# A change to a kernel

A Trainium2 kernel in raw Bass. Each change is traced through the code before it is run; then its result is given, and at the end why.

## The inputs

From the reference program:

~~~python
kernel_name = 'mk_xattn_ffn_d1_seqx_r8_7d802f'
~~~

The reference program's inputs, by name, type and shape:

~~~text
x: float32 [8, 56, 128]
ctx_768: float32 [8, 1500, 96]
L0_xattn_Wq: float32 [128, 512]
L0_xattn_Wk: float32 [96, 512]
L0_xattn_Wv: float32 [96, 512]
L0_xattn_Wout: float32 [512, 128]
L0_xattn_bout: float32 [128]
L0_ffn_clip_x: float32 [1]
L0_ffn_clip_down: float32 [1]
L0_ffn_w_gate: float32 [352, 128]
L0_ffn_w_up: float32 [352, 128]
L0_ffn_w_down: float32 [128, 352]
~~~

## The kernel

This version passes the check below. Parts that the changes do not touch are left out, as marked.

~~~python
import concourse.bass as bass
from concourse import mybir
from contextlib import ExitStack
F32 = mybir.dt.float32
F32R = mybir.dt.float32r
BF16 = mybir.dt.bfloat16
I8 = mybir.dt.int8
ACT = mybir.ActivationFunctionType
ALU = mybir.AluOpType
AX = mybir.AxisListType
B, S, D = 8, 56, 128
M, C = 1500, 96
H, DH = 8, 64
F = 352
KT = 125
T = M // KT
HQ = H * S
G = 4
GQ = HQ // G
MC = 500
NM = M // MC
CHUNKS = G * NM
PAIRS = B // 2
TOK = 2 * S
ALLTOK = B * S
LAG = 3
LO_POOL = tuple(range(0, T, 2))
LO_DVE = tuple(range(1, T, 2))
HALF_T = T // 2
THIRD_T = T // 3
FIRST_CHUNK_PLAN = (0, 0, 1, 0, 1, 2, 2, 2, 2, 2)
FULL_HEADS = 2
LOOP_QUERIES = ((4, 5), (6,), (7,))
HP = H // 2
RING = 4
SCALE = DH ** -0.5
EPS = 1e-5
QMAX = 127.0
CTX_ROWS = (slice(0, 112), slice(112, KT))
PACKED = [(g, j) for g in range(2) for j in range(3)]
HALVES = [slice(0, ALLTOK // 2), slice(ALLTOK // 2, ALLTOK)]
FT = [(0, 128), (128, 128), (256, 96)]
def chunks_at(b, t):
    if t >= T - 2:
        return [(b + 2, t - (T - 2))] if b + 2 < B else []
    if b + 1 >= B:
        return []
    if b == 0:
        return [(1, c) for c in range(sum(FIRST_CHUNK_PLAN[:t]), sum(FIRST_CHUNK_PLAN[:t + 1]))]
    if b == B - 2:
        return [(b + 1, c) for c in ((2, 3) if t == 0 else (t + 3,) if t + 3 < CHUNKS else ())]
    return [(b + 1, t + 2)]
def lo_before(n, tiles):
    return len(tiles) * (n // T) + sum(t < n % T for t in tiles)
def program(nc, x_d, ctxT_d, ctx_d, wqkT_d, wvT_d, wout_d, misc_d, wg_d, wu_d, wd_d, out_d):
    stack = ExitStack()
    with stack:
        def sb(name, shape, dt=F32):
            return stack.enter_context(nc.sbuf_tensor(name, shape, dt))
        def ps(name, cols=512, dt=F32):
            return stack.enter_context(nc.psum_tensor(name, [128, cols], dt))
        def sem(name):
            return stack.enter_context(nc.semaphore(name))
# ... lines 64 to 86 left out
        stats2, mv2 = sb("stats2", [TOK, 6]), sb("mv2", [TOK, 2])
        veps2, rstd2, nt2 = sb("veps2", [TOK, 1]), sb("rstd2", [TOK, 1]), sb("nt2", [TOK, 1])
        late_stats, late_mv = sb("late_stats", [TOK, 6]), sb("late_mv", [TOK, 2])
        shift2 = sb("shift2", [TOK, 1])
        late_veps, late_rstd, late_nt = sb("late_veps", [TOK, 1]), sb("late_rstd", [TOK, 1]), sb("late_nt", [TOK, 1])
        late_x, late_max = sb("late_x", [TOK, D]), sb("late_max", [TOK, 1])
        q_hi = sb("q_hi", [C + 1, B, HQ], F32R)
# ... lines 94 to 102 left out
        e_full = sb("e_full", [KT, RING, HQ])
# ... lines 104 to 130 left out
        hs = sb("hs", [128, 3])
        h8 = sb("h8", [128, 3, ALLTOK], I8)
        hq = sb("hq", [128, 3, ALLTOK], BF16)
        x1T, y = sb("x1T", [D, ALLTOK]), sb("y", [D, ALLTOK])
        warm = sb("warm", [1, 2])
        filler = sb("filler", [128, 1], BF16)
        q_full = [buf[0:C, j, TOK:ALLTOK] for buf in (silu, hh) for j in range(3)]
        p_sw = ps("p_sw", 2 * 512)
        p_m = ps("p_m", NM * 512)
        p_n = ps("p_n", NM * 512)
        p_s = [p_sw[:, 512 * i:512 * i + 512] for i in range(2)]
        p_mb = [p_m[:, 512 * i:512 * i + 512] for i in range(NM)]
        p_nb = [p_n[:, 512 * i:512 * i + 512] for i in range(NM)]
        p_o, p_x = p_nb[0:2], p_nb[2]
        q_banks = [p_s[1], p_s[0], p_mb[0], p_mb[1], p_o[1], p_mb[2], p_mb[1], p_o[1]]
        qk_banks = [p_s, p_nb[0:2], p_s, p_s]
        first_q = [bank[0:C, 2 * TOK * k:2 * TOK * (k + 1)] for bank in (p_x, p_s[1]) for k in range(2)]
        g0_banks = [p_x, p_o[1]]
        g_banks = [None, p_x, p_s[1]]
        u0_banks = [p_mb[0], p_s[0]]
        u2_banks = [p_mb[2], p_o[0]]
        u_banks = p_mb
        xh_banks = [p_o[0], p_s[1]]
        y_banks = [p_o[0], p_o[1]]
        names = """
            x0_loaded x_loaded vo_loaded misc_loaded ffn_loaded filler_made warm_made ident_made consts_made ones_made minus_made minus_copied
            ln_step ln0_step pow_made xn_made xn3_made xnT_made xnT_copied wqk_made wqk_copied wvo_made wvo_copied clip_exp clip_step
            first_q_made first_q_hi_made first_q_full_made ctxT0_hi_made ctxT0_rest_made ctxT1_hi_made first_ctxT_lo_made first_ctx_hi_made
            first_q_lo_made first_max_made xn0_made shift_made xb_made q_made q_hi_made q_full_made q_lo_made last_q_lo_made row_made ctxT_hi_made ctxT_lo_made ctx_hi_made ctx_lo_made
            max_scored chunk_max_made max_made scored exp_made lo_made lo_dve_made pv_done norm_step attn_made last_attn_made
            projected x1_made x1_kept ln2_step veps2_made pow2_made x_centred xh_made inverted inv_second inv_third late_x_made last_centred shift2_made late_projected late_kept late_step late_veps_made late_pow late_xh_made
            w_step w_quantised sig_spread wT_made wT_copied
            xhT_made x1T_made x1T_copied xmax3_step xmax_step xmax_spread xscale_made x8_made x_quantised
            gate_made up_made up2_made silu_made h_made last_h_made h_step hmax_ready hmax_spread hs_made
            h8_made h1_quantised h_quantised y_made y_step out_stored""".split()
        sems = {n: sem(n) for n in names}
        s = type("Sems", (), sems)
# ... lines 168 to 173 left out
        block = stack.enter_context(nc.Block())
        def pair0(tile, heads):
            return tile[0:C, 0:2, heads.start * S:heads.stop * S].rearrange("p b (h i) -> p h b i", i=S)
        def by_batch(bank):
            return bank.rearrange("p (h b i) -> p h b i", b=2, i=S)
        def key_piece(k):
            return slice(k * MC, (k + 1) * MC)
        def wait_ctxT_hi(eng, b, k):
            if b == 0 and k == 0:
                eng.wait_ge(s.ctxT0_hi_made, 1)
            elif b == 0:
                eng.wait_ge(s.ctxT0_rest_made, k)
            elif b == 1:
                eng.wait_ge(s.ctxT1_hi_made, k + 1)
            else:
                eng.wait_ge(s.ctxT_hi_made, NM * (b - 2) + k + 1)
        def wait_ctxT_lo(eng, b):
            if b == 0:
                eng.wait_ge(s.first_ctxT_lo_made, NM)
            else:
                eng.wait_ge(s.ctxT_lo_made, NM * b)
        def wait_ctxT_in(eng, b):
            if b % 2:
                eng.wait_ge(ctxT_loaded[1], 16 * (b // 2 + 1))
            else:
                eng.wait_ge(ctxT_loaded[0], 16 * (b // 2))
        @block.sync
        def _(sp):
            def load_ctxT(b):
                sp.dma_start(ctxT_in[b % 2][:, :], ctxT_d[b, :, :]).then_inc(ctxT_loaded[b % 2], 16)
            def load_ctx(b):
                for rows in CTX_ROWS:
                    sp.dma_start(ctx_in[b % 2][rows, :, :].rearrange("k t c -> k (t c)"), ctx_d[b, rows, :])\
                        .then_inc(ctx_loaded[b % 2], 16)
            def move_max(b, g):
                sp.wait_ge(s.max_made, G * (b - 1) + g + 1)
                sp.dma_start(q_hi[C:C + 1, b, g * GQ:(g + 1) * GQ].bitcast(F32),
                             maxima[b % 2][:, g:g + 1]).then_inc(max_moved[b % 2], 16)
# ... lines 212 to 247 left out
            sp.wait_ge(s.y_step, 2)
            sp.dma_start(out_d[:, HALVES[0]], y[:, HALVES[0]]).then_inc(s.out_stored, 16)
            sp.wait_ge(s.out_stored, 32)
        @block.gpsimd
        def _(pool):
# ... lines 253 to 270 left out
            pool.wait_ge(s.pow_made, 2)
            three = slice(1, PAIRS)
            pool.tensor_tensor(nt[:, three], rstd[:, three], rstd[:, three], ALU.mult).then_inc(s.pow_made, 1)
            pool.wait_ge(s.pow_made, 3)
            pool.tensor_tensor(nt[:, three], nt[:, three], veps[:, three], ALU.mult).then_inc(s.pow_made, 1)
            pool.wait_ge(s.pow_made, 4)
            pool.tensor_scalar(nt[:, three], nt[:, three], 3.0, None, ALU.subtract).then_inc(s.pow_made, 1)
            pool.wait_ge(s.pow_made, 5)
            pool.tensor_tensor(rstd[:, three], nt[:, three], rstd[:, three], ALU.mult).then_inc(s.pow_made, 1)
            pool.wait_ge(s.pow_made, 6)
            pool.tensor_tensor(nt[:, three], minus_mean[:, three], rstd[:, three], ALU.mult).then_inc(s.shift_made, 1)
            pool.wait_ge(s.shift_made, 1)
            pool.tensor_scalar(xn[:, 3, :], x_in[:, 3, :], mv[:, 3, 0:1], rstd[:, 3:4], ALU.subtract, ALU.mult).then_inc(s.xn3_made, 1)
            pool.wait_ge(s.ctxT0_hi_made, 1)
            pool.wait_ge(s.ctxT0_rest_made, 2)
            for k in range(NM):
                pool.tensor_tensor(ctxT_lo[0][:, key_piece(k)], ctxT_in[0][:, key_piece(k)], ctxT_hi[0][0:C, key_piece(k)],
                                   ALU.subtract).then_inc(s.first_ctxT_lo_made, 1)
            pool.wait_ge(s.first_q_full_made, 3)
            def split_first_q_lo(b):
                pool.tensor_tensor(q_lo[:, b, :], e_full[0:C, b, :], q_hi[0:C, b, :], ALU.subtract)\
                    .then_inc(s.first_q_lo_made, 1)
                pool.wait_ge(s.first_q_lo_made, b + 1)
            split_first_q_lo(0)
            pool.wait_ge(ctx_loaded[0], 32)
            pool.tensor_copy(ctx_hi[0][:, :, 0:C], ctx_in[0][:, :, :]).then_inc(s.first_ctx_hi_made, 1)
            pool.wait_ge(s.first_ctx_hi_made, 1)
            def split_q_lo(h):
                pool.wait_ge(s.q_full_made, h + 1)
                pool.tensor_tensor(q_lo[:, 2:B, h * S:(h + 1) * S],
                                   q_full[h].rearrange("p (b i) -> p b i", i=S),
                                   q_hi[0:C, 2:B, h * S:(h + 1) * S], ALU.subtract).then_inc(s.q_lo_made, 1)
                pool.wait_ge(s.q_lo_made, h + 1)
            def split_ctxT_lo(b, k):
                wait_ctxT_hi(pool, b, k)
                if k == 0 and b >= 2:
                    pool.wait_ge(s.scored, T * (b - 1))
                pool.tensor_tensor(ctxT_lo[b % 2][:, key_piece(k)], ctxT_in[b % 2][:, key_piece(k)],
                                   ctxT_hi[b % 3][0:C, key_piece(k)], ALU.subtract).then_inc(s.ctxT_lo_made, 1)
                pool.wait_ge(s.ctxT_lo_made, NM * (b - 1) + k + 1)
            def split_ctx_lo(b, k):
                if b:
                    pool.wait_ge(s.ctx_hi_made, 2 * (b - 1) + (1 if k == 0 else 2))
                if k == 0 and b >= 2:
                    pool.wait_ge(s.pv_done, T * (b - 1))
                tiles = slice(k * THIRD_T, (k + 1) * THIRD_T)
                pool.tensor_tensor(ctx_lo[b % 2][:, tiles, :], ctx_in[b % 2][:, tiles, :], ctx_hi[b % 2][:, tiles, 0:C],
                                   ALU.subtract).then_inc(s.ctx_lo_made, 1)
                pool.wait_ge(s.ctx_lo_made, 3 * b + k + 1)
# ... lines 320 to 380 left out
            pool.wait_ge(s.up2_made, 1)
            pool.tensor_tensor(hh[0:96, 2, HALVES[1]], silu[0:96, 2, HALVES[1]], up2[:, HALVES[1]], ALU.mult)\
                .then_inc(s.last_h_made, 1)
        @block.scalar
        def _(act):
# ... lines 386 to 388 left out
            def copy_wqk(j, banks):
                act.wait_ge(s.wqk_made, j + 1)
                act.activation(wqk[:, :, j, :], banks[:, 0:1024].rearrange("d (k c) -> d k c", k=2)[:, :, 0:C], ACT.Copy)\
                    .then_inc(s.wqk_copied, 1)
            def split_first_q(g):
                act.wait_ge(s.first_q_made, g + 1)
                heads = slice(2 * g, 2 * g + 2)
                act.activation(pair0(q_hi, heads), by_batch(first_q[g]), ACT.Copy).then_inc(s.first_q_hi_made, 1)
                act.activation(pair0(e_full, heads), by_batch(first_q[g]), ACT.Copy).then_inc(s.first_q_full_made, 1)
            copy_wqk(0, p_sw)
            act.wait_ge(s.xnT_made, 1)
            act.activation(xnT[:, 0:TOK], p_mb[2][:, 0:TOK], ACT.Copy, scale=-0.5).then_inc(s.xnT_copied, 1)
            split_first_q(0)
            copy_wqk(1, p_n)
            def normalised(p):
                act.activation(xn[:, p, :], x_in[:, p, :], ACT.Identity, bias=nt[:, p:p + 1], scale=rstd[:, p:p + 1])\
                    .then_inc(s.xn_made, 1)
            split_first_q(1)
            act.wait_ge(s.wqk_made, 3)
            act.activation(wqk[:, :, 2:HP, :].rearrange("d k j c -> d k (j c)"),
                           p_sw[:, 0:1024].rearrange("d (k c) -> d k c", k=2)[:, :, 0:2 * C], ACT.Copy).then_inc(s.wqk_copied, 1)
            act.wait_ge(s.shift_made, 1)
            normalised(1)
            normalised(2)
            act.wait_ge(s.first_q_made, G)
            for g in range(2, G):
                act.activation(pair0(q_hi, slice(2 * g, 2 * g + 2)), by_batch(first_q[g]), ACT.Copy).then_inc(s.first_q_hi_made, 1)
            act.wait_ge(s.xnT_made, 2)
            act.activation(xnT[:, TOK:ALLTOK], p_s[0][:, 0:ALLTOK - TOK], ACT.Copy, scale=-0.5).then_inc(s.xnT_copied, 1)
            act.activation(pair0(e_full, slice(4, H)), by_batch(p_s[1][0:C, 0:HQ]), ACT.Copy).then_inc(s.first_q_full_made, 1)
            def row_copy():
                act.wait_ge(s.row_made, 1)
                act.activation(q_hi[C:C + 1, 0, 2 * GQ:HQ], p_mb[2][C:C + 1, 2 * GQ:HQ], ACT.Copy).then_inc(max_moved[0], 32)
            def split_q(h):
                q_psum = q_banks[h][0:C, TOK:ALLTOK]
                act.wait_ge(s.q_made, h + 1)
                act.activation(q_hi[0:C, 2:B, h * S:(h + 1) * S], q_psum.rearrange("p (b i) -> p b i", i=S), ACT.Copy)\
                    .then_inc(s.q_hi_made, 1)
                if h < FULL_HEADS:
                    act.activation(q_full[h], q_psum, ACT.Copy).then_inc(s.q_full_made, 1)
            def ctxT1_hi(k):
                if k == 0:
                    wait_ctxT_in(act, 1)
                act.activation(ctxT_hi[1][0:C, key_piece(k)], ctxT_in[1][:, key_piece(k)], ACT.Copy)\
                    .then_inc(s.ctxT1_hi_made, 1)
            ctxT1_hi(0)
# ... lines 435 to 439 left out
            def split_ctxT_hi(b, k):
                if k == 0:
                    wait_ctxT_in(act, b)
                    if b >= 3:
                        act.wait_ge(s.scored, T * (b - 2))
                act.activation(ctxT_hi[b % 3][0:C, key_piece(k)], ctxT_in[b % 2][:, key_piece(k)], ACT.Copy)\
                    .then_inc(s.ctxT_hi_made, 1)
            def split_ctx_hi(b, k):
                if k == 0:
                    act.wait_ge(ctx_loaded[b % 2], 32 * (b // 2 + 1))
                    if b >= 2:
                        act.wait_ge(s.pv_done, T * (b - 1))
                tiles = slice(k * HALF_T, (k + 1) * HALF_T)
                act.activation(ctx_hi[b % 2][:, tiles, 0:C], ctx_in[b % 2][:, tiles, :], ACT.Copy)\
                    .then_inc(s.ctx_hi_made, 1)
            for n in range(T * B):
# ... lines 456 to 460 left out
                if b == 2 and t in (1, 2, 5):
                    j = t // 2
                    act.activation(wvo[C:128, :, j, :], wvo[32 * j:32 * j + 32, :, 3, :], ACT.Copy).then_inc(s.wvo_copied, 1)
                if b == 1 and t == 2:
                    act.wait_ge(s.misc_loaded, 16)
# ... lines 466 to 474 left out
                else:
                    if b == 1 and t == 11:
                        act.wait_ge(s.wvo_made, 1)
                        for par, bank in enumerate((p_o[0], p_x)):
                            act.activation(wvo[0:C, :, par::2, :], bank[0:C, 0:HP * D].rearrange("p (g j c) -> p g j c", g=2, c=D),
                                           ACT.Copy).then_inc(s.wvo_copied, 1)
                    if n == LO_DVE[0]:
                        act.wait_ge(s.first_max_made, G)
# ... lines 483 to 499 left out
            for k in range(2):
                blocks = slice(k * (HQ // 64), (k + 1) * (HQ // 64))
                act.wait_ge(s.inverted, k + 1)
                act.activation(inv_t[32:64, blocks], inv_t[0:32, blocks], ACT.Copy).then_inc(s.inv_second, 1)
            act.wait_ge(s.late_projected, 1)
            act.activation(x1[:, PAIRS - 2, :], p_o[0][0:TOK, 0:D], ACT.Copy).then_inc(s.late_kept, 1)
            act.activation(warm[:, :], sig127[0:1, :], ACT.Silu)
            act.wait_ge(s.shift2_made, 1)
            act.activation(x1_now[:, :], p_x[0:TOK, 0:D], ACT.Identity, bias=shift2[:, :], scale=0.5)\
                .then_inc(s.last_centred, 1)
            for k, dst in enumerate((wgT[:, :], wuT[:, :], wdT[:, :, :])):
                src = p_mb[k].bitcast(BF16)
                if k == 2:
                    act.wait_ge(s.late_x_made, 1)
                    act.wait_ge(s.late_pow, 3)
                    act.activation(xh[:, PAIRS - 2, :], late_x[:, :], ACT.Copy, scale=late_rstd[:, :]).then_inc(s.late_xh_made, 1)
                act.wait_ge(s.wT_made, k + 1)
                if k < 2:
                    act.activation(dst, src[:, 0:F], ACT.Copy).then_inc(s.wT_copied, 1)
                else:
                    act.activation(dst[:, 0:2, :], src[:, 0:2 * D].rearrange("p (f n) -> p f n", n=D), ACT.Copy)
                    act.activation(dst[0:96, 2, :], src[0:96, 2 * D:3 * D], ACT.Copy).then_inc(s.wT_copied, 1)
            act.wait_ge(s.x1T_made, 1)
            act.activation(x1T[:, :], p_s[0][:, 0:ALLTOK], ACT.Copy).then_inc(s.x1T_copied, 1)
            act.wait_ge(s.xmax_step, 5)
            others = HALVES[1]
            act.activation(x8[:, others], xh_banks[1][:, others], ACT.Copy, scale=xs[:, 2:3]).then_inc(s.x8_made, 1)
            act.wait_ge(s.xscale_made, 1)
            for k, cols in enumerate(HALVES):
# ... lines 529 to 540 left out
            act.wait_ge(s.hs_made, 1)
            act.activation(h8[:, 1, :], hh[:, 1, 0:ALLTOK], ACT.Copy, scale=hs[:, 2:3]).then_inc(s.h8_made, 1)
            act.wait_ge(s.h8_made, 1)
            for cols in HALVES:
                act.activation(hq[:, 1, cols], h8[:, 1, cols], ACT.Copy).then_inc(s.h1_quantised, 1)
            act.wait_ge(s.y_step, 3)
            act.dma_start(out_d[:, HALVES[1]], y[:, HALVES[1]]).then_inc(s.out_stored, 16)
        @block.vector
        def _(dve):
# ... lines 550 to 557 left out
            dve.wait_ge(s.ln0_step, 2)
            dve.tensor_scalar(veps[:, 0:1], mv[:, 0, 1:2], EPS, None, ALU.add).then_inc(s.ln0_step, 1)
            dve.wait_ge(s.x_loaded, 16)
            for p in range(1, PAIRS):
# ... lines 562 to 578 left out
            dve.tensor_scalar(minus_mean[:, 1:PAIRS], mv[:, 1:PAIRS, 0], -1.0, None, ALU.mult)
            dve.tensor_scalar(veps[:, 1:PAIRS], mv[:, 1:PAIRS, 1], EPS, None, ALU.add).then_inc(s.ln_step, 1)
            dve.wait_ge(first_ctxT_loaded[0], 16)
            dve.tensor_copy(ctxT_hi[0][0:C, key_piece(0)], ctxT_in[0][:, key_piece(0)]).then_inc(s.ctxT0_hi_made, 1)
# ... lines 583 to 585 left out
            def first_max(g):
                dve.wait_ge(s.max_scored, NM * (g + 1))
                banks = (p_m, p_n)[g % 2][0:GQ, :].rearrange("p (k c) -> p k c", k=NM)
                dve.reduce_max(maxima[0][:, g:g + 1], banks[:, :, 0:MC], AX.XY).then_inc(s.first_max_made, 1)
            def split_q_lo(h):
                dve.wait_ge(s.q_hi_made, h + 1)
                heads_q = slice(h * S, (h + 1) * S)
                dve.tensor_tensor(q_lo[:, 2:B, heads_q],
                                  q_banks[h][0:C, TOK:ALLTOK].rearrange("p (b i) -> p b i", i=S),
                                  q_hi[0:C, 2:B, heads_q], ALU.subtract).then_inc(s.last_q_lo_made, 1)
            def chunk(b, c):
                dve.wait_ge(s.max_scored, CHUNKS * b + c + 1)
                dve.reduce_max(chunk_max[:, c // NM, c % NM:c % NM + 1], p_mb[c % NM][0:GQ, 0:MC], AX.X)\
                    .then_inc(s.chunk_max_made, 1)
            def group(b, g):
                dve.wait_ge(s.chunk_max_made, CHUNKS * (b - 1) + NM * g + NM)
                dve.reduce_max(maxima[b % 2][:, g:g + 1], chunk_max[:, g, :], AX.X).then_inc(s.max_made, 1)
            for g in range(G):
                first_max(g)
            def e_lo_from_psum(n):
                k = n % RING
                dve.wait_ge(s.exp_made, 2 * n + 2)
                dve.tensor_tensor(e_lo[:, k, :], p_x[0:KT, 0:HQ], e_hi[:, k, :], ALU.subtract).then_inc(s.lo_dve_made, 1)
            def normalise(b, par, step):
                done = 5 * b
                if step == 0:
                    dve.wait_ge(s.pv_done, T * b + T)
                    dve.transpose(den_t[:, :], p_o[par][C:128, 0:HQ]).then_inc(s.norm_step, 1)
                elif step == 1:
                    dve.wait_ge(s.norm_step, done + 1)
# ... lines 616 to 641 left out
                def columns(k, cols, blocks, heads):
                    dve.transpose(den_t[:, cols], p_o[1][C:128, cols]).then_inc(step[k], 1)
                def invert(k, cols, blocks, heads):
                    dve.wait_ge(step[k], 1)
                    dve.reciprocal(inv_t[0:32, blocks], den_t[:, cols].rearrange("p (k j) -> p k j", j=32)[:, :, 0])\
                        .then_inc(s.inverted, 1)
                def rows(k, cols, blocks, heads):
                    dve.wait_ge(s.inverted, k + 1)
                    dve.wait_ge(s.inv_second, k + 1)
                    dve.wait_ge(s.inv_third, k + 1)
                    dve.transpose(inv[:, cols], inv_t[:, blocks].unsqueeze(2).to_broadcast([C, n_blocks, 32]))\
                        .then_inc(step[k], 1)
                def scale(first, n_heads):
                    cols = slice(first * S, (first + n_heads) * S)
                    dve.tensor_tensor(attn[0:C, first // 4, first % 4:first % 4 + n_heads, 1, :],
                                      p_o[1][0:C, cols].rearrange("p (h i) -> p h i", i=S),
                                      inv[:, cols].rearrange("p (h i) -> p h i", i=S), ALU.mult)\
                        .then_inc(s.last_attn_made, 1)
# ... lines 660 to 672 left out
            def residual(p, step):
# ... lines 674 to 683 left out
                elif step == 2:
                    dve.wait_ge(s.ln2_step, 2 * p + 1)
                    dve.tensor_scalar(x1[:, p, :], x1_now[:, :], 1.0, None, ALU.mult).then_inc(s.x1_kept, 1)
                    dve.bn_aggr(mv2[:, :], stats2[:, :]).then_inc(s.ln2_step, 1)
                else:
                    dve.wait_ge(s.ln2_step, 2 * p + 2)
                    dve.tensor_scalar(veps2[:, :], mv2[:, 1:2], EPS, None, ALU.add).then_inc(s.veps2_made, 1)
            def layernorm2(p):
                dve.tensor_scalar(x1_now[:, :], x1_now[:, :], mv2[:, 0:1], None, ALU.subtract)\
                    .then_inc(s.x_centred, 1)
                dve.wait_ge(s.pow2_made, 4 * p + 4)
                dve.wait_ge(s.x_centred, p + 1)
                dve.tensor_scalar(xh[:, p, :], x1_now[:, :], rstd2[:, :], -0.5, ALU.mult, ALU.mult).then_inc(s.xh_made, 1)
# ... lines 697 to 699 left out
            def quantise_weights(step):
                if step == 0:
                    dve.wait_ge(s.ffn_loaded, 80)
                    for k, w in ((0, wg), (3, wu)):
                        dve.reduce_max(wmax[:, k:k + 2], w[:, 0:2, :], AX.X, apply_absolute_value=True)
                        dve.reduce_max(wmax[0:96, k + 2:k + 3], w[0:96, 2, :], AX.X, apply_absolute_value=True)
                    dve.reduce_max(wmax[:, 6:7], wd[:, :], AX.X, apply_absolute_value=True).then_inc(s.w_step, 1)
                elif step == 1:
                    dve.wait_ge(s.w_step, 2)
                    dve.tensor_scalar(wscale[:, :], wmax[:, :], 1.0 / QMAX, None, ALU.mult).then_inc(s.w_step, 1)
                    dve.wait_ge(s.w_step, 3)
                    dve.reciprocal(winv[:, :], wscale[:, :]).then_inc(s.w_step, 1)
                elif step < 4:
                    dve.wait_ge(s.w_step, 4)
                    for w, q, r, cols in (jobs[0:3], jobs[3:])[step - 2]:
                        dve.tensor_scalar(w8[0:w.shape[0], cols], w, r, None, ALU.mult).then_inc(s.w_step, 1)
                else:
                    for n in (range(4), range(4, 7))[step - 4]:
# ... lines 718 to 720 left out
            for b in range(B):
# ... lines 722 to 724 left out
                for t in range(T):
# ... lines 726 to 755 left out
                    if b == B - 1 and t == 6:
                        dve.reduce_max(xmax[:, 0:2], xh[:, 0:2, :], AX.X, apply_absolute_value=True).then_inc(s.xmax3_step, 1)
                    if b == B - 1 and t == 8:
                        dve.wait_ge(s.xmax3_step, 1)
                        dve.reduce_max(xmax[:, 3:4], xmax[:, 0:2], AX.X).then_inc(s.xmax3_step, 1)
                    if b == B - 1 and t == 9:
                        dve.wait_ge(s.xmax3_step, 2)
                        dve.tensor_scalar(xmax[:, 2:3], xmax[:, 3:4], -1.0, None, ALU.mult).then_inc(s.xmax_step, 1)
            e_lo_from_psum(T * B - 1)
            normalise_last()
            late = PAIRS - 2
            dve.wait_ge(s.late_kept, 1)
            dve.bn_stats(late_stats[:, :], x1[:, late, :]).then_inc(s.late_step, 1)
            dve.wait_ge(s.late_step, 1)
            dve.bn_aggr(late_mv[:, :], late_stats[:, :]).then_inc(s.late_step, 1)
            dve.wait_ge(s.late_step, 2)
            dve.tensor_scalar(late_veps[:, :], late_mv[:, 1:2], EPS, None, ALU.add).then_inc(s.late_veps_made, 1)
            dve.tensor_scalar(late_x[:, :], x1[:, late, :], late_mv[:, 0:1], -0.5, ALU.subtract, ALU.mult)\
                .then_inc(s.late_x_made, 1)
            dve.wait_ge(s.projected, PAIRS - 1)
            dve.bn_stats(stats2[:, :], p_x[0:TOK, 0:D]).then_inc(s.ln2_step, 1)
            dve.wait_ge(s.ln2_step, 2 * PAIRS - 3)
            dve.bn_aggr(mv2[:, :], stats2[:, :]).then_inc(s.ln2_step, 1)
            dve.wait_ge(s.ln2_step, 2 * PAIRS - 2)
            dve.tensor_scalar(veps2[:, :], mv2[:, 1:2], EPS, None, ALU.add).then_inc(s.veps2_made, 1)
            dve.tensor_scalar(shift2[:, :], mv2[:, 0:1], -0.5, None, ALU.mult).then_inc(s.shift2_made, 1)
            dve.wait_ge(s.late_x_made, 1)
            dve.reduce_max(late_max[:, :], late_x[:, :], AX.X, apply_absolute_value=True).then_inc(s.late_step, 1)
            dve.wait_ge(s.late_pow, 2)
            dve.scalar_tensor_tensor(late_rstd[:, :], late_nt[:, :], 3.0, late_rstd[:, :], ALU.subtract, ALU.mult)\
                .then_inc(s.late_pow, 1)
            dve.wait_ge(s.last_centred, 1)
            dve.reduce_max(xmax1[:, :], x1_now[:, :], AX.X, apply_absolute_value=True).then_inc(s.xmax_step, 1)
            dve.wait_ge(s.xmax_step, 1)
            dve.wait_ge(s.late_pow, 3)
            dve.wait_ge(s.late_step, 3)
            dve.scalar_tensor_tensor(xmax[:, 2:3], late_max[:, :], late_rstd[:, :], xmax[:, 2:3], ALU.mult, ALU.min)\
                .then_inc(s.late_step, 1)
            dve.wait_ge(s.pow2_made, 4 * (PAIRS - 2) + 1)
            newton_one(dve, rstd2[:, :], nt2[:, :], veps2[:, :], s.ln2_step, 2 * (PAIRS - 1))
            dve.wait_ge(s.xmax_step, 2)
            dve.wait_ge(s.late_step, 4)
            dve.scalar_tensor_tensor(xmax[:, 3:4], xmax1[:, :], rstd2[:, :], xmax[:, 2:3], ALU.mult, ALU.min)\
                .then_inc(s.xmax_step, 1)
            dve.tensor_scalar(xh[:, PAIRS - 1, :], x1_now[:, :], rstd2[:, :], -1.0, ALU.mult, ALU.mult)\
                .then_inc(s.xh_made, 1)
            dve.tensor_copy(x1[:, PAIRS - 1, :], p_x[0:TOK, 0:D]).then_inc(s.x1_kept, 1)
            dve.wait_ge(s.xmax_spread, 1)
            dve.reduce_max(xs[:, 1:2], p_mb[0][:, 0:TOK], AX.X).then_inc(s.xmax_step, 1)
            dve.wait_ge(s.xmax_step, 4)
            dve.reciprocal(xs[:, 2:3], xs[:, 1:2]).then_inc(s.xmax_step, 1)
            own, others = HALVES
            dve.wait_ge(s.xmax_step, 5)
            dve.wait_ge(s.xhT_made, 1)
            dve.tensor_scalar(x8[:, own], xh_banks[0][:, own], xs[:, 2:3], None, ALU.mult).then_inc(s.xmax_step, 1)
            dve.wait_ge(s.xmax_step, 6)
            dve.tensor_copy(xq[:, own], x8[:, own]).then_inc(s.x_quantised, 1)
            dve.tensor_scalar(xscale[:, :], wscale[:, 0:6], xs[:, 1:2], None, ALU.mult).then_inc(s.xscale_made, 1)
            dve.wait_ge(s.x8_made, 1)
            dve.tensor_copy(xq[:, others], x8[:, others]).then_inc(s.x_quantised, 1)
            def multiply(f, bank, cols, n_silu, n_up):
                fn = FT[f][1]
                dve.wait_ge(s.up_made, n_up)
                dve.wait_ge(s.silu_made, n_silu)
                dve.scalar_tensor_tensor(hh[0:fn, f, cols], bank[0:fn, cols], xscale[0:fn, 3 + f:4 + f],
                                         silu[0:fn, f, cols], ALU.mult, ALU.mult).then_inc(s.h_made, 1)
            for k, cols in enumerate(HALVES):
                multiply(0, u0_banks[k], cols, k + 1, k + 1)
            multiply(2, u2_banks[0], own, 3, 3)
            dve.wait_ge(s.h_made, 2)
            dve.reduce_max(h_flat[:, 3 * ALLTOK:3 * ALLTOK + 1], hh[:, 0, :], AX.X, apply_absolute_value=True).then_inc(s.h_step, 1)
            multiply(1, u_banks[1], slice(0, ALLTOK), 4, 4)
            dve.wait_ge(s.h_made, 4)
            dve.wait_ge(s.last_h_made, 1)
            dve.wait_ge(s.h_step, 1)
            dve.reduce_max(hmax1[:, :], h_flat[:, ALLTOK:3 * ALLTOK + 1], AX.X, apply_absolute_value=True)\
                .then_inc(s.hmax_ready, 1)
            dve.wait_ge(s.hmax_spread, 1)
            dve.reduce_max(hs[:, 1:2], p_o[0][:, 0:128], AX.X).then_inc(s.h_step, 1)
            dve.wait_ge(s.h_step, 2)
            dve.reciprocal(hs[:, 2:3], hs[:, 1:2]).then_inc(s.hs_made, 1)
            dve.wait_ge(s.hs_made, 1)
            for f in (0, 2):
                fn = FT[f][1]
                dve.tensor_scalar(h8[0:fn, f, :], hh[0:fn, f, 0:ALLTOK], hs[0:fn, 2:3], None, ALU.mult).then_inc(s.h_step, 1)
            dve.wait_ge(s.h_step, 3)
            dve.tensor_copy(hq[:, 0, :], h8[:, 0, :]).then_inc(s.h_quantised, 1)
            dve.wait_ge(s.h_step, 4)
            for cols in HALVES:
                dve.tensor_copy(hq[0:96, 2, cols], h8[0:96, 2, cols]).then_inc(s.h_quantised, 1)
            dve.tensor_tensor(hs[:, 0:1], hs[:, 1:2], wscale[:, 6:7], ALU.mult).then_inc(s.y_step, 1)
            dve.wait_ge(s.y_step, 1)
            for k, cols in enumerate(HALVES):
                dve.wait_ge(s.y_made, k + 1)
                dve.scalar_tensor_tensor(y[:, cols], y_banks[k][:, 0:ALLTOK // 2], hs[:, 0:1], x1T[:, cols],
                                         ALU.mult, ALU.add).then_inc(s.y_step, 1)
        @block.tensor
        def _(pe):
            def busy(n, bank, cols=512):
                for _ in range(n):
                    pe.matmul(bank[:, 0:cols], filler[:, :].to_broadcast([128, 128]),
                              filler[:, :].to_broadcast([128, cols]), start=True, stop=True)
            pe.wait_ge(s.filler_made, 1)
            busy(7, p_x)
            def weights_qk(j):
                if j < HP - 1:
                    pe.wait_ge(qk_loaded[j], 16)
                if j == 2:
                    pe.wait_ge(s.wqk_copied, 1)
                at = C if j == HP - 1 else 0
                for k in range(2):
                    rows = slice(k * DH, (k + 1) * DH)
                    last = pe.matmul(qk_banks[j][k][:, at:at + C], wqkT[rows, j, 0:D], wqkT[rows, j, D:D + C], start=True, stop=True)
                return last
            weights_qk(0).then_inc(s.wqk_made, 1)
            busy(3, p_x, 128)
            pe.wait_ge(s.ident_made, 2)
            pe.wait_ge(s.xn0_made, 1)
            pe.transpose(p_mb[2][:, 0:TOK], xn[:, 0, :], ident[0:TOK, 0:TOK]).then_inc(s.xnT_made, 1)
            busy(5, p_x, 128)
            def first_max_chunks(g):
                pe.wait_ge(s.first_q_hi_made, g + 1)
                if g >= 2:
                    pe.wait_ge(s.first_max_made, g - 1)
                for k in range(NM):
                    if g == 1 and k == 2:
                        pe.wait_ge(s.first_q_full_made, 2)
                    if g == 0:
                        wait_ctxT_hi(pe, 0, k)
                    pe.matmul((p_mb, p_nb)[g % 2][k][0:GQ, 0:MC], q_hi[0:C, 0, g * GQ:(g + 1) * GQ],
                              ctxT_hi[0][0:C, key_piece(k)], start=True, stop=True).then_inc(s.max_scored, 1)
# ... lines 887 to 912 left out
            def scores_hi(n):
                b, t = divmod(n, T)
                if t == 0:
                    pe.wait_ge(max_moved[b % 2], 16 * G * (b // 2 + 1))
                pe.matmul(p_s[n % 2][0:KT, 0:HQ], ctxT_hi[b % 3][:, t * KT:(t + 1) * KT], q_hi[:, b, :], start=False, stop=True)\
                    .then_inc(s.scored, 1)
# ... lines 919 to 943 left out
            def project(p):
                pe.wait_ge(s.attn_made, 2 * p + 2)
                if p == 0:
                    pe.wait_ge(s.wvo_copied, 5)
                for n, (g, j) in enumerate(PACKED):
                    last = pe.matmul(p_o[1][0:TOK, 0:D], attn[:, g, j, :, :].rearrange("c b i -> c (b i)"), wvo[:, g, j, :],
                                     start=(n == 0), stop=(n == 5))
                last.then_inc(s.projected, 1)
            def project_late(p):
                pe.wait_ge(s.attn_made, B - 1)
                pe.matmul(p_o[0][0:TOK, 0:D], ident[0:TOK, 0:TOK], xb[:, p, :], start=True, stop=False)
                for n, (g, j) in enumerate(PACKED):
                    last = pe.matmul(p_o[0][0:TOK, 0:D], attn_late[:, g, j, :, :].rearrange("c b i -> c (b i)"),
                                     wvo[:, g, j, :], start=False, stop=(n == 5))
                last.then_inc(s.late_projected, 1)
            def project_last(p):
                pe.wait_ge(s.lo_dve_made, len(LO_DVE) * B)
                pe.wait_ge(s.x1_made, PAIRS - 2)
                pe.matmul(p_x[0:TOK, 0:D], ident[0:TOK, 0:TOK], xb[:, p, :], start=True, stop=False)
                for h in range(H):
                    pe.wait_ge(s.last_attn_made, 1 + h // 2)
                    last = pe.matmul(p_x[0:TOK, 0:D], attn[0:C, h // 4, h % 4, :, :].rearrange("c b i -> c (b i)"),
                                     wvo[0:C, h // 4, h % 4, :], start=False, stop=(h == H - 1))
                last.then_inc(s.projected, 1)
            def weights_vo():
                pe.wait_ge(s.vo_loaded, 32)
                pe.wait_ge(s.attn_made, 1)
                pe.wait_ge(s.lo_dve_made, lo_before(T + 11, LO_DVE))
                for j in range(HP):
                    for k, bank in enumerate((p_o[0], p_x)):
                        rows = slice(k * DH, (k + 1) * DH)
                        last = pe.matmul(bank[0:C, j * D:(j + 1) * D], wvT[rows, j, :], wout[rows, j, :],
                                         start=True, stop=True)
                last.then_inc(s.wvo_made, 1)
            def transpose_weights(k):
                o = p_mb[k].bitcast(BF16)
                for f, (f0, fn) in enumerate(FT):
                    if k < 2:
                        last = pe.transpose(o[:, f0:f0 + fn], (wg_q, wu_q)[k][0:fn, f, :], ident16[0:fn, 0:fn])
                    else:
                        last = pe.transpose(o[0:fn, f * D:(f + 1) * D], wd_q[:, f0:f0 + fn], ident16[:, :])
                last.then_inc(s.wT_made, 1)
            def query(h):
                if h == 0:
                    pe.wait_ge(s.first_q_full_made, 3)
                elif h == 1:
                    pe.wait_ge(s.xnT_copied, 2)
                elif h < 4:
                    pe.wait_ge(s.first_max_made, G - 1)
                elif h == 4:
                    pe.wait_ge(s.first_max_made, G)
                elif h >= 6:
                    pe.wait_ge(s.last_q_lo_made, h - 4)
                pe.matmul(q_banks[h][0:C, TOK:ALLTOK], wqk[:, h % 2, h // 2, :], xnT[:, TOK:ALLTOK], start=True, stop=True)\
                    .then_inc(s.q_made, 1)
            def row(g):
                return pe.matmul(p_mb[2][C:C + 1, g * GQ:(g + 1) * GQ], maxima[0][:, g:g + 1], ident[0:GQ, 0:GQ],
                                 start=True, stop=True)
            def first_queries(g):
                for k in range(2):
                    last = pe.matmul(first_q[g][:, k * TOK:(k + 1) * TOK], wqk[:, k, g, :], xnT[:, 0:TOK], start=True, stop=True)
                last.then_inc(s.first_q_made, 1)
            pe.wait_ge(s.wqk_copied, 1)
            pe.wait_ge(s.xnT_copied, 1)
            first_queries(0)
            weights_qk(1).then_inc(s.wqk_made, 1)
            busy(2, p_s[0], 128)
            first_max_chunks(0)
            pe.wait_ge(s.wqk_copied, 2)
            pe.wait_ge(s.first_q_full_made, 1)
            first_queries(1)
            weights_qk(2)
            weights_qk(3).then_inc(s.wqk_made, 1)
            first_max_chunks(1)
            pe.wait_ge(s.wqk_copied, 3)
            first_queries(2)
            first_queries(3)
            pe.wait_ge(s.xn_made, 2)
            pe.wait_ge(s.xn3_made, 1)
            for p in range(1, PAIRS):
                last = pe.transpose(p_s[0][:, (p - 1) * TOK:p * TOK], xn[:, p, :], ident[0:TOK, 0:TOK])
            last.then_inc(s.xnT_made, 1)
            first_max_chunks(2)
            first_max_chunks(3)
            pe.wait_ge(s.xnT_copied, 2)
            query(0)
            query(1)
            query(2)
            pe.wait_ge(s.first_max_made, G - 1)
            row(2)
            pe.wait_ge(s.first_max_made, G)
            row(3).then_inc(s.row_made, 1)
            query(3)
            pe.wait_ge(s.ones_made, 2)
            pe.wait_ge(s.minus_made, 1)
            scores_lo(0)
            for n in range(T * B):
                b, t = divmod(n, T)
# ... lines 1042 to 1086 left out
            pe.wait_ge(s.x1_kept, PAIRS - 1)
            pe.transpose(p_s[0][:, (PAIRS - 1) * TOK:PAIRS * TOK], x1[:, PAIRS - 1, :], ident[0:TOK, 0:TOK])\
                .then_inc(s.x1T_made, 1)
            pe.wait_ge(s.wT_copied, 3)
            busy(5, p_mb[1])
            pe.wait_ge(s.x1T_copied, 1)
            def gate(f):
                f0, fn = FT[f]
                pe.matmul(g_banks[f][0:fn, 0:ALLTOK], wgT[:, f0:f0 + fn], xq[:, :], start=True, stop=True)\
                    .then_inc(s.gate_made, 1)
            for k, cols in enumerate(HALVES):
                pe.wait_ge(s.x_quantised, k + 1)
                pe.matmul(g0_banks[k][:, cols], wgT[:, 0:128], xq[:, cols], start=True, stop=True).then_inc(s.gate_made, 1)
                pe.matmul(u0_banks[k][:, cols], wuT[:, 0:128], xq[:, cols], start=True, stop=True).then_inc(s.up_made, 1)
            pe.wait_ge(s.x8_made, 1)
            gate(2)
            for k in (1, 0):
                last = pe.matmul(u2_banks[k][0:96, HALVES[k]], wuT[:, 256:F], xq[:, HALVES[k]], start=True, stop=True)
            last.then_inc(s.up_made, 1)
            pe.wait_ge(s.silu_made, 1)
            gate(1)
            pe.matmul(u_banks[1][:, 0:ALLTOK], wuT[:, 128:256], xq[:, :], start=True, stop=True).then_inc(s.up_made, 1)
            pe.wait_ge(s.silu_made, 2)
            busy(11, p_o[1])
            pe.wait_ge(s.hmax_ready, 1)
            pe.matmul(p_o[0][:, 0:128], hmax1[:, 0:1].to_broadcast([128, 128]), ident_sig[1][:, :],
                      start=True, stop=True).then_inc(s.hmax_spread, 1)
            busy(7, p_o[1])
            pe.wait_ge(s.h_quantised, 1)
            for k, cols in enumerate(HALVES):
                pe.matmul(y_banks[k][:, 0:ALLTOK // 2], wdT[:, 0, :], hq[:, 0, cols], start=True, stop=False)
            for k, cols in enumerate(HALVES):
                pe.wait_ge(s.h1_quantised, k + 1)
                pe.matmul(y_banks[k][:, 0:ALLTOK // 2], wdT[:, 1, :], hq[:, 1, cols], start=False, stop=False)
                pe.wait_ge(s.h_quantised, k + 2)
                pe.matmul(y_banks[k][:, 0:ALLTOK // 2], wdT[0:96, 2, :], hq[0:96, 2, cols], start=False, stop=True)\
                    .then_inc(s.y_made, 1)
def newton_one(dve, r, t, v, step, n):
    dve.scalar_tensor_tensor(t, r, r, v, ALU.mult, ALU.mult).then_inc(step, 1)
    dve.wait_ge(step, n + 1)
    dve.scalar_tensor_tensor(r, t, 3.0, r, ALU.subtract, ALU.mult).then_inc(step, 1)
    dve.wait_ge(step, n + 2)
def kernel(x, ctx_768, L0_xattn_Wq, L0_xattn_Wk, L0_xattn_Wv, L0_xattn_Wout, L0_xattn_bout,
           L0_ffn_clip_x, L0_ffn_clip_down, L0_ffn_w_gate, L0_ffn_w_up, L0_ffn_w_down):
    import numpy as np
    from concourse import bacc
    from concourse.bass_utils import run_bass_kernel_spmd
    a = {k: np.asarray(v) for k, v in locals().items() if k not in ("np", "bacc", "run_bass_kernel_spmd")}
    ctx = a["ctx_768"]
    arrays = {
# ... lines 1137 to 1143 left out
        "wout_d": a["L0_xattn_Wout"].reshape(HP, 2, DH, D).transpose(1, 2, 0, 3).reshape(2 * DH, HP, D),
        "misc_d": np.concatenate([np.broadcast_to(a["L0_xattn_bout"][None], (128, D)),
                                  np.broadcast_to(a["L0_ffn_clip_x"][None], (128, 1)),
                                  np.broadcast_to(a["L0_ffn_clip_down"][None], (128, 1))], axis=1),
        "wg_d": a["L0_ffn_w_gate"], "wu_d": a["L0_ffn_w_up"], "wd_d": a["L0_ffn_w_down"],
    }
    arrays = {k: np.ascontiguousarray(v) for k, v in arrays.items()}
    nc = bacc.Bacc("TRN2", target_bir_lowering=False, num_devices=1)
    args = [nc.dram_tensor(k, v.shape, mybir.dt.from_np(v.dtype), kind="ExternalInput").ap() for k, v in arrays.items()]
    out = nc.dram_tensor("out_d", (D, ALLTOK), F32, kind="ExternalOutput").ap()
# ... lines 1154 to 1158 left out
~~~

## The check

Each version is built for the chip and then run in the instruction-level simulator with its race detector on. The run must end, and the outputs must be finite and agree with the reference within bounds. A version can fail by a data race, a semaphore race, a deadlock, NaN or inf, wrong values, a read of memory that it has not written, or a refusal by the build. The simulator fills memory that was never written with NaN and refuses most reads of bytes that still belong to an earlier tile. The race detector takes semaphore waits and drains, with what follows from them, as order. Queue order serves between TensorE's matmuls and transposes, except in the row-tile case below; on another engine it does not order a compute instruction's write after an earlier compute instruction's read, whatever the distance. It also counts as data races, when nothing orders them, two engines on one PSUM bank and 32-partition quadrant, reads included; two matmuls from different row tiles of one tiling mode into one bank and quadrant; and two Pool instructions in which different Q7 cores both read or both write the same 16 partitions, the cores being counted from each operand's start partition. A wait on an engine's compute instruction covers its earlier compute instructions. Most reads of SBUF or PSUM bytes last written under another tensor's name are refused, padding included.

## Change 1, to the kernel above

~~~diff
--- before.py
+++ after.py
@@ -408,10 +408,9 @@
             act.activation(wqk[:, :, 2:HP, :].rearrange("d k j c -> d k (j c)"),
                            p_sw[:, 0:1024].rearrange("d (k c) -> d k c", k=2)[:, :, 0:2 * C], ACT.Copy).then_inc(s.wqk_copied, 1)
             act.wait_ge(s.shift_made, 1)
-            normalised(1)
-            normalised(2)
-            act.wait_ge(s.first_q_made, G)
             for g in range(2, G):
+                normalised(g - 1)
+                act.wait_ge(s.first_q_made, g + 1)
                 act.activation(pair0(q_hi, slice(2 * g, 2 * g + 2)), by_batch(first_q[g]), ACT.Copy).then_inc(s.first_q_hi_made, 1)
             act.wait_ge(s.xnT_made, 2)
             act.activation(xnT[:, TOK:ALLTOK], p_s[0][:, 0:ALLTOK - TOK], ACT.Copy, scale=-0.5).then_inc(s.xnT_copied, 1)
@@ -772,15 +771,15 @@
             dve.tensor_scalar(late_veps[:, :], late_mv[:, 1:2], EPS, None, ALU.add).then_inc(s.late_veps_made, 1)
             dve.tensor_scalar(late_x[:, :], x1[:, late, :], late_mv[:, 0:1], -0.5, ALU.subtract, ALU.mult)\
                 .then_inc(s.late_x_made, 1)
+            dve.wait_ge(s.late_x_made, 1)
+            dve.reduce_max(late_max[:, :], late_x[:, :], AX.X, apply_absolute_value=True).then_inc(s.late_step, 1)
             dve.wait_ge(s.projected, PAIRS - 1)
             dve.bn_stats(stats2[:, :], p_x[0:TOK, 0:D]).then_inc(s.ln2_step, 1)
             dve.wait_ge(s.ln2_step, 2 * PAIRS - 3)
             dve.bn_aggr(mv2[:, :], stats2[:, :]).then_inc(s.ln2_step, 1)
             dve.wait_ge(s.ln2_step, 2 * PAIRS - 2)
+            dve.tensor_scalar(shift2[:, :], mv2[:, 0:1], -0.5, None, ALU.mult).then_inc(s.shift2_made, 1)
             dve.tensor_scalar(veps2[:, :], mv2[:, 1:2], EPS, None, ALU.add).then_inc(s.veps2_made, 1)
-            dve.tensor_scalar(shift2[:, :], mv2[:, 0:1], -0.5, None, ALU.mult).then_inc(s.shift2_made, 1)
-            dve.wait_ge(s.late_x_made, 1)
-            dve.reduce_max(late_max[:, :], late_x[:, :], AX.X, apply_absolute_value=True).then_inc(s.late_step, 1)
             dve.wait_ge(s.late_pow, 2)
             dve.scalar_tensor_tensor(late_rstd[:, :], late_nt[:, :], 3.0, late_rstd[:, :], ALU.subtract, ALU.mult)\
                 .then_inc(s.late_pow, 1)
@@ -838,11 +837,11 @@
             for f in (0, 2):
                 fn = FT[f][1]
                 dve.tensor_scalar(h8[0:fn, f, :], hh[0:fn, f, 0:ALLTOK], hs[0:fn, 2:3], None, ALU.mult).then_inc(s.h_step, 1)
-            dve.wait_ge(s.h_step, 3)
-            dve.tensor_copy(hq[:, 0, :], h8[:, 0, :]).then_inc(s.h_quantised, 1)
             dve.wait_ge(s.h_step, 4)
             for cols in HALVES:
-                dve.tensor_copy(hq[0:96, 2, cols], h8[0:96, 2, cols]).then_inc(s.h_quantised, 1)
+                for f in (0, 2):
+                    fn = FT[f][1]
+                    dve.tensor_copy(hq[0:fn, f, cols], h8[0:fn, f, cols]).then_inc(s.h_quantised, 1)
             dve.tensor_tensor(hs[:, 0:1], hs[:, 1:2], wscale[:, 6:7], ALU.mult).then_inc(s.y_step, 1)
             dve.wait_ge(s.y_step, 1)
             for k, cols in enumerate(HALVES):
@@ -1018,12 +1017,12 @@
             pe.wait_ge(s.wqk_copied, 3)
             first_queries(2)
             first_queries(3)
+            first_max_chunks(2)
             pe.wait_ge(s.xn_made, 2)
             pe.wait_ge(s.xn3_made, 1)
             for p in range(1, PAIRS):
                 last = pe.transpose(p_s[0][:, (p - 1) * TOK:p * TOK], xn[:, p, :], ident[0:TOK, 0:TOK])
             last.then_inc(s.xnT_made, 1)
-            first_max_chunks(2)
             first_max_chunks(3)
             pe.wait_ge(s.xnT_copied, 2)
             query(0)
@@ -1112,13 +1111,12 @@
             pe.matmul(p_o[0][:, 0:128], hmax1[:, 0:1].to_broadcast([128, 128]), ident_sig[1][:, :],
                       start=True, stop=True).then_inc(s.hmax_spread, 1)
             busy(7, p_o[1])
-            pe.wait_ge(s.h_quantised, 1)
             for k, cols in enumerate(HALVES):
+                pe.wait_ge(s.h_quantised, 2 * k + 1)
                 pe.matmul(y_banks[k][:, 0:ALLTOK // 2], wdT[:, 0, :], hq[:, 0, cols], start=True, stop=False)
-            for k, cols in enumerate(HALVES):
                 pe.wait_ge(s.h1_quantised, k + 1)
                 pe.matmul(y_banks[k][:, 0:ALLTOK // 2], wdT[:, 1, :], hq[:, 1, cols], start=False, stop=False)
-                pe.wait_ge(s.h_quantised, k + 2)
+                pe.wait_ge(s.h_quantised, 2 * k + 2)
                 pe.matmul(y_banks[k][:, 0:ALLTOK // 2], wdT[0:96, 2, :], hq[0:96, 2, cols], start=False, stop=True)\
                     .then_inc(s.y_made, 1)
 def newton_one(dve, r, t, v, step, n):
~~~

### Trace

Step 1. The hunks, in order.
- ACT prologue: `normalised(1)`, `normalised(2)` and one wait `first_q_made >= G` become a loop. g=2 does normalised(1), waits 3 and copies `first_q[2]`. g=3 does normalised(2), waits 4 and copies `first_q[3]`. Touches xn, q_hi, and the PSUM bank of `first_q[2:4]`.
- DVE tail: `reduce_max(late_max...)`, with its wait on `late_x_made`, moves ahead of the `projected` wait. `shift2` now precedes `veps2`. Semaphores late_step, shift2_made, veps2_made.
- DVE: the hq copies are cut into (half, f) pieces, four increments of `h_quantised` instead of three, behind `h_step >= 4`.
- PE prologue: `first_max_chunks(2)` moves before the three transposes into p_s[0].
- PE end: the y matmuls run half by half with waits 2k+1 and 2k+2; banks p_o[0] and p_o[1].

Step 2. The ACT loop: where do `first_q[2]` and `first_q[3]` live? The list is `[bank[0:C, 2 * TOK * k:2 * TOK * (k + 1)] for bank in (p_x, p_s[1]) for k in range(2)]`, with TOK=112. Index 2 is p_s[1] columns 0:224 and index 3 is p_s[1] columns 224:448. Both occupy partitions 0:96, so quadrants 0, 1 and 2 of a single 2 KiB bank (448 fp32 is 1792 bytes).

Step 3. What does PE do around those writes? It waits `wqk_copied >= 3`, then issues `first_queries(2)` and `first_queries(3)` with no wait between. Each performs two matmuls, and the last of each increments `first_q_made`. So value 3 arrives when the second matmul into columns 0:224 is complete, and the two matmuls into 224:448 come right behind it, with value 4 at their end.

Step 4. Can ACT read p_s[1] while PE writes it? For g=2, ACT runs normalised(1), then passes `act.wait_ge(s.first_q_made, 3)`, and reads `by_batch(first_q[2])`, which is p_s[1][0:96, 0:224]. The wait covers first_queries(2) and everything earlier on PE, not first_queries(3). In the other direction, does first_queries(3) wait for ACT's read? Its last wait is `wqk_copied >= 3`, incremented by the ACT copy before `shift_made`, hence before the read. No later ACT increment stands between. The pair (PE write of 224:448, ACT read of 0:224) is unordered. The columns are disjoint, but the Trainium skill's PSUM page says that a ScalarE access and a TensorE write on one bank and 32-partition quadrant collide even at disjoint columns, and that protection must go by bank and quadrant. The removed line `act.wait_ge(s.first_q_made, G)` in front of both copies was what gave the order. The check counts this pair as a race.

Step 5. Could another chain order it anyway? Between the two points ACT also does `wait_ge(s.shift_made, 1)`, which comes from Pool after `pow_made` steps. The printed part of that Pool chain contains no wait on first_q_made, and some Pool lines before it are left out. For those to help they would have to wait, directly or through another engine, for PE's work through `first_queries(3)`, as with `first_q_made >= 4`, but shift_made is needed only for the layer-norm values of x, and nothing printed points that way. The normalised(1) activation takes time but carries no order with PE. On the printed lines the race stands.

Step 6. The g=3 trip: the wait for 4 covers PE's writes of p_s[1] through `first_queries(3)`. The later e_full copy of `p_s[1][0:C, 0:HQ]` also follows it on ACT, and `query(0)`, which writes p_s[1], comes after `xnT_copied >= 2`. `query(0)` targets columns 112:448 and so overlaps the e_full copy's columns; its wait is `first_q_full_made >= 3`, incremented by that copy. Closed.

Step 7. Moved `first_max_chunks(2)`: does it deadlock? It waits `first_q_hi_made >= 3` and `first_max_made >= 1`. ACT gives the third hi increment in trip g=2, needing only shift_made and first_q_made 3, both available. DVE gives first_max(0) after `max_scored >= 3`. The transposes then wait `xn_made >= 2`, given by ACT's normalised(2), which needs nothing from PE after that. `first_max_chunks(3)` needs hi 4, first_max_made 2. No cycle appears. Its banks are p_mb[0..2], freed by first_max(0). The operand is q_hi batch 0, columns 224:336, written by the g=2 copy; ACT's g=3 copy writes 336:448, which is disjoint.

Step 8. The transposes into p_s[0]: its earlier reader, the wqk copy of p_sw, is covered by `wqk_copied >= 3`. ACT reads p_s[0] after `xnT_made >= 2`, the last transpose. In order.

Step 9. DVE tail: do the late_step counts still hold? bn_stats gives 1, bn_aggr 2, the moved reduce_max 3, the min gives 4. The waits `late_step, 3` and `late_step, 4` come after, unchanged. late_max has its input ordered by `late_x_made >= 1`. ACT's reader of late_x only reads. shift2 reads mv2 after `ln2_step >= 6`, and ACT waits `shift2_made >= 1`, which covers DVE's bn_stats read of p_x, so ACT's read and this DVE read do not share that bank at once. veps2 has its own `veps2_made`. Its earlier position gave ACT nothing that ACT reads.

Step 10. The h_quantised counts: values 1 (half 0, f=0), 2 (half 0, f=2), 3 (half 1, f=0), 4 (half 1, f=2). PE waits 1, 2 for k=0 and 3, 4 for k=1, each matching the piece read. h_step reaches 4 after both h8 writes (1 and 2 earlier, 3 and 4 from the loop), so all h8 inputs are covered. Rows: fn is 128 and 96, as the matmuls read.

Step 11. The y groups: k=0 runs start, middle, stop in p_o[0], then k=1 in p_o[1]. Each bank has one group, so no start flag clears another's bits. DVE reads p_o[0] after `y_made >= 1` while PE writes p_o[1]: different banks. DVE's earlier read of p_o[0] for hs[:, 1:2] precedes h_quantised 1. Sound.

Step 12. Weighing. The other moves hold on their counts and waits. The reduced wait of step 4 leaves ACT's read of p_s[1] unordered with first_queries(3) on the same bank and quadrants, by the dependency structure rather than by timing. The expected first failure is a data race of the PSUM bank kind, in the prologue.

Verdict before the run: it fails with a data race (chance of passing: 4 in 100).

### Result

The version failed with a data race.

~~~text
PsumBankConflict: PSUM bank conflict (core 0): Activation READ(p_sw) and the earlier PE WRITE(p_sw) both use PSUM bank 1, partitions 0-31, and nothing orders them: the earlier instruction is PE instruction #40 and engine Activation is only synchronized with PE instructions through #38.
Prior Instruction I-1834 :  PE Matmult out=[dt.float32@p_sw_set+848:[[1024, 96], [1, 112]]] in=[dt.float32@xnT_set:[[448, 128], [1, 112]], dt.float32@wqk_set+672:[[768, 128], [1, 96]]] start_tensor_calc=True stop_tensor_calc=True tile_size=(128, 128) tile_position=(0, 0)  update:S[first_q_made]++1
Current Instruction I-569 : ACT Activation wait:S[first_q_made]>=3 out=[dt.float32r@q_hi_set+224:[[3584, 96], [56, 2], [448, 2], [1, 56]]] in=[dt.float32@p_sw_set+512:[[1024, 96], [1, 224]], 0, 1, 0] func=ActivationFunctionType.Copy  update:S[first_q_hi_made]++1
~~~

## Trying a fix

Step 4 found it: PE #40, writing `p_sw` at +848 (p_s[1] columns 336:448), is the second matmul of `first_queries(3)`; Activation's read at +512 waits only for `first_q_made>=3`, reaching #38. The repair must wait for `G` before either copy.

~~~diff
--- before.py
+++ after.py
@@ -411,5 +411,5 @@
             for g in range(2, G):
                 normalised(g - 1)
-                act.wait_ge(s.first_q_made, g + 1)
+                act.wait_ge(s.first_q_made, G)
                 act.activation(pair0(q_hi, slice(2 * g, 2 * g + 2)), by_batch(first_q[g]), ACT.Copy).then_inc(s.first_q_hi_made, 1)
             act.wait_ge(s.xnT_made, 2)
~~~

Count 4 comes with the last matmul of `first_queries(3)`, so both ACT copies follow every PE write of that bank. PE issues both query groups before `first_max_chunks(2)` waits for ACT, so the higher count closes no cycle. The interleaved `normalised` calls and the other moves stay. What remains is a second fault hidden behind the first, in the moved tail or the `h_quantised` counts; recounted, those hold, so a pass is likely. Chance of passing: 92 in 100.

The patched version passed the check.

The run confirms that one wait for 4 before both copies cures the fault, and the check finds no second one behind it. The g=2 copy gives up its chance to start during `first_queries(3)`; the interleaved `normalised` calls and the other hunks stay. The forecast's "every PE write of that bank" is too wide: `query(0)` writes `p_s[1]` later. The wait for `G` is not the only possible repair either: on the printed lines, a PE wait for `first_q_hi_made >= 3` before `first_queries(3)` would order the same pair the other way; that was not run. The patched version was not run on a chip.

## Why change 1 failed

The rule that decides the case is on the Trainium skill's PSUM page: two engines on one bank and 32-partition quadrant need an order, even at disjoint columns. Before the change, `act.wait_ge(s.first_q_made, G)` in front of both reads gave that order.

A chip is exposed too: the PSUM page reports measured collisions between a TensorE write and a ScalarE read, with an error status and mostly wrong read data. Whether these two instructions would overlap in time was not run.

The trace in hindsight. The forecast of a data race was right, and step 4 decided it on the bank layout of step 2. Step 5 rested partly on Pool lines left out before `pow_made`; the message settles that doubt, since Activation is synchronised with PE only through #38. The patched version keeps the moves of steps 7 to 11 and passes with them together.

To carry over. When one wait before several PSUM reads is split into a smaller wait for each, check whether the writes not yet waited for share a bank and 32-partition quadrant with the earlier reads, even at disjoint columns, and whether anything else orders them.
